# A change to a kernel

A Trainium2 kernel in raw Bass. Each change is traced through the code before it is run; then its result is given, and at the end why.

## The inputs

From the reference program:

~~~python
kernel_name = 'mk_adaln_d1_jaxref_r8_2f5bc7'
~~~

The reference program's inputs, by name, type and shape:

~~~text
L0_attn_x: float32 [16, 256, 128]
L0_attn_W_DQ: float32 [128, 32]
L0_attn_W_UQ: float32 [32, 128]
L0_attn_W_QR: float32 [32, 64]
L0_attn_W_DKV: float32 [128, 32]
L0_attn_W_UK: float32 [32, 128]
L0_attn_W_UV: float32 [32, 128]
L0_attn_W_KR: float32 [128, 4]
L0_attn_W_O: float32 [128, 128]
L0_ffn_norm_weight: float32 [128]
L0_ffn_router_weight: float32 [8, 128]
L0_ffn_gate_up_weight: float32 [8, 704, 128]
L0_ffn_down_weight: float32 [8, 128, 352]
L0_ffn_residual_alpha: float32 []
L0_c: float32 [16, 128]
L0_wmod: float32 [128, 768]
~~~

## The kernel

This version passes the check below. Parts that the changes do not touch are left out, as marked.

~~~python
import math
import numpy as np
import concourse.bass as bass
from concourse import mybir
from contextlib import ExitStack
B, S, D = 16, 256, 128
P = 128
T = S // P
H, DH, DR, DL = 16, 8, 4, 32
DQK = DH + DR
E, HID = 8, 352
HW = 3 * P
NT = B * T
NTOK = B * S
SG = 8
STATS_AFTER = {-1: 1, 0: 2, 1: 3}
LN_EPS, RMS_EPS = 1e-5, 1e-6
SCALE = 1.0 / math.sqrt(DQK)
E_HI = float(np.exp(np.float32(80.0) * np.float32(SCALE)))
E_LO = float(np.exp(np.float32(-80.0) * np.float32(SCALE)))
RG = 4
NQ = H // RG
ROWS = DH + 4 * DR
GROUP = 32
RR = H * DR + 3 * DR
STAGES = (-3, -2, -1, 0, 1, 2, 3)
VW = 32
HALF = 16
QBLK = NTOK // P + 1
QROWS = QBLK * P
DUMMY = E * QBLK
NBLK = (2 * NTOK) // P + E - 1
EARLY = 12
FIRST = 37
assert FIRST <= (EARLY * 2 * S - E * (P - 1)) // P
PAYW = D + 3
PADID = 1 << 20
C_ID, C_UT, C_ONE, C_MASK, C_TRIG = 0, 128, 256, 384, 512
C_IOTA = C_TRIG + 2 * S
C_BASE0 = C_IOTA + E
C_IDS = C_BASE0 + E
C_BLK = C_IDS + 4 * B
C_PAD = C_BLK + 1
CW = C_PAD + PAYW
W_DQ, W_DKV, W_UQR = 0, 128, 256
W_UKV = W_UQR + H * (DH + DR)
W_KR = W_UKV + 2 * H * DH
W_O = W_KR + 3 * DR
W_R = W_O + D
W_NW = W_R + E
W_AL = W_NW + 1
W_CT = W_AL + 1
WW = W_CT + B
F_Q, F_R = 0, 128
F_K = F_R + RR
F_V = F_K + 128
FW = F_V + 128
def adaln_kernel(nc, x, consts, wsmall, wmod, gup, down, out):
    fp32, bf16 = mybir.dt.float32, mybir.dt.bfloat16
    i32, u32 = mybir.dt.int32, mybir.dt.uint32
    ALU, ACT, AX = mybir.AluOpType, mybir.ActivationFunctionType, mybir.AxisListType
    queue = nc.dram_tensor("queue", [(DUMMY + 1) * P, PAYW], fp32).ap()
    ydram = nc.dram_tensor("ydram", [2 * NTOK, D], fp32).ap()
    qdram = nc.dram_tensor("qdram", [2, ROWS, RG, NQ, S], fp32).ap()
    kdram = nc.dram_tensor("kdram", [2, DH, RG, NQ, S], fp32).ap()
    krope = nc.dram_tensor("krope", [2, 4 * DR, NQ, S], fp32).ap()
    modrow = nc.dram_tensor("modrow", [B, 4 * D], fp32).ap()
    ctx = ExitStack()
    with ctx:
        def sb(name, shape, dt=fp32):
            return ctx.enter_context(nc.sbuf_tensor(name, shape, dt))
        def sem(name):
            return ctx.enter_context(nc.semaphore(name))
# ... lines 74 to 77 left out
        gu = sb("gu", [P, E * 2 * HID])
        dn = sb("dn", [P, E * 3 * D])
# ... lines 80 to 108 left out
        at = sb("at", [P, T, H * DH])
# ... lines 110 to 138 left out
        SC = ctx.enter_context(nc.psum_tensor("SC", [P, RG, 512], fp32))
        OB, FA, FB, BK = (ctx.enter_context(nc.psum_tensor(n, [P, 512], fp32)) for n in ("OB", "FA", "FB", "BK"))
# ... lines 141 to 154 left out
        DMA = 16
        def need(eng, sm, value):
            if isinstance(value, int) and value <= 0:
                return
            eng.wait_ge(sm, value)
        def apart(eng):
            eng.wait_ge(s["cst_in"], DMA)
        def schedule(emit):
            for i in range(-3, B):
                emit(i, *[0 <= i - behind < B for behind in STAGES])
        def batches(i):
            return [i - behind for behind in STAGES]
        def par(b):
            return b % 2
        def half(b):
            return b // 2
        def xtile(b, t=0, n=T):
            return slice((b * T + t) * D, (b * T + t + n) * D)
        def col(b):
            return slice(b, b + 1)
        NE1 = E - 1
        XBUF = 12
        DEEP = 3
# ... lines 178 to 184 left out
        gw = sb("gw", [P, NE1])
        bf_ = sb("bf_", [P, 4])
        bi = sb("bi", [P, 2, 2], i32)
        done = sb("done", [P, E])
        ends = sb("ends", [P, E])
        xb = sb("xb", [P, XBUF, PAYW])
        xTs = sb("xTs", [P, DEEP, P])
        sg = sb("sg", [P, 2, HW])
        hidT = sb("hidT", [P, DEEP, HW])
        wgu = sb("wgu", [P, 2, 2, HW])
        ysb = sb("ysb", [P, XBUF, D])
        gba = stq[:, :, :, :].rearrange("p a j n -> p (a j n)").rearrange("p (b d) -> p b d", d=D)
        NCH = 8
        TCH = NT // NCH
        ybuf = [pt[:, 2 * n:2 * n + 2, :, :].rearrange("p j i c -> p (j i c)") for n in range(2)]
        GUB, XP, YP = (SC[:, 0:2, :], SC[:, 2:4, :]), FA, OB
        SUMS = {1: FA, 3: FB, 5: BK, 7: OB}
        names2 = """table_step table_ready pad_ready padded z_wgu wgu_ready gba_in xt_done xts_ready gu_done
            sg_ready hid_ready y_done y_ready yin0 yin1 yin2 yin3 yin4 yin5 yin6 yin7
            sum0 sum1 sum2 sum3 out_done""".split()
        s.update({n: sem(n) for n in names2})
        xb_in = [sem(f"xb_in{n}") for n in range(XBUF)]
        yscat = [sem(f"yscat{n}") for n in range(XBUF)]
        def slot(b):
            return b % XBUF
        def uses(b):
            return b // XBUF
        REGS = 4
        def listed(b, kind):
            j, part = (b, 0) if b < FIRST else (b - FIRST, 1)
            return bi[j:j + 1, part, kind:kind + 1]
        def expert_registers(eng):
            experts = [eng.alloc_register(f"expert{n}") for n in range(REGS)]
            def load(b):
                if b >= NBLK:
                    return
                if b in (0, FIRST):
                    need(eng, s["table_ready"], 1 + (b == FIRST))
                eng.reg_load([experts[b % REGS]], listed(b, 0))
            def expert(b):
                return nc.snap(experts[b % REGS]).with_bounds(min_val=0, max_val=E - 1)
            return load, expert
        block = ctx.enter_context(nc.Block())
        @block.sync
        def _(sp):
            xv = x.rearrange("b (t p) d -> p (b t) d", p=P)
            xs = xall[:, :].rearrange("p (n d) -> p n d", d=D)
            sp.dma_start(xs[:, 0:8, :], xv[:, 0:8, :]).then_inc(s["x_in0"], DMA)
            sp.dma_start(ws[:, :], wsmall).then_inc(s["ws_in"], DMA)
            sp.dma_start(wm[:, :], wmod).then_inc(s["wm_in"], DMA)
            sp.dma_start(cst[:, :], consts).then_inc(s["cst_in"], DMA)
            for n in range(1, 4):
                sp.dma_start(xs[:, 8 * n:8 * n + 8, :], xv[:, 8 * n:8 * n + 8, :]).then_inc(s["x_in"], DMA)
            sp.dma_start(gu[:, :], gup).then_inc(s["w_in"], DMA)
            sp.wait_ge(s["mrow_ready"], 1)
            sp.dma_start(modrow, mrow[:, :]).then_inc(s["modrow_out"], DMA)
# ... lines 241 to 243 left out
            def load_bc(a):
                apart(sp)
                need(sp, s["h2_ready"], a - 1)
                src = modrow[col(a), 0:3 * D].to_broadcast([P, 3 * D])
                sp.dma_start(bc[:, par(a), :], src).then_inc(bc_in[par(a)], DMA)
            def section(dram, f, first, rows):
                return dram[par(f)][first:first + rows].rearrange("r i j n -> (r i j) n")
            def keys_out(f):
                need(sp, s["cont_ready"], f + 1)
                need(sp, stk_in[par(f)], half(f) * (DMA * 2 * RG))
                sp.dma_start(section(kdram, f, 0, DH), cont[:, par(f), 1, :]).then_inc(s["k_out"], DMA)
                need(sp, s["rope_ready"], f + 1)
                for c in range(2):
                    rows = krope[par(f)][2 * DR * c:2 * DR * (c + 1)]
                    src = rope[H * DR + DR * c:H * DR + DR * c + 2 * DR, par(f), c:c + 1, :]
                    sp.dma_start(rows, src.to_broadcast([2 * DR, NQ, S])).then_inc(s["k_out"], DMA)
            def queries_out(f):
                need(sp, stq_in[par(f)], half(f) * (DMA * RG))
                sp.dma_start(section(qdram, f, 0, DH), cont[:, par(f), 0, :]).then_inc(s["q_out"], DMA)
                for n in range(2):
                    rows = section(qdram, f, DH + 2 * DR * n, 2 * DR).rearrange("(c p) n -> p c n", c=2)
                    sp.dma_start(rows, rope[0:H * DR, par(f), :, :]).then_inc(s["q_out"], DMA)
            def keys_in(v):
                need(sp, s["k_out"], 3 * DMA * (v + 1))
                need(sp, s["sc_done"], NQ * v - NQ)
                for i in range(RG):
                    sp.dma_start(stk[GROUP * i:GROUP * i + DH, par(v), :, :], kdram[par(v)][:, i])\
                      .then_inc(stk_in[par(v)], DMA)
                    sp.dma_start(stk[GROUP * i + DH:GROUP * i + ROWS, par(v), :, :], krope[par(v)])\
                      .then_inc(stk_in[par(v)], DMA)
            def stack(dram, dst, arrived, written, f):
                need(sp, s[written], 3 * DMA * (f + 1))
                need(sp, s["sc_done"], NQ * f - NQ)
                for i in range(RG):
                    sp.dma_start(dst[GROUP * i:GROUP * i + ROWS, par(f), :, :], dram[par(f)][:, i])\
                      .then_inc(arrived[par(f)], DMA)
            def emit(i, pre, front, vproj, attn, back, norm, route):
# ... lines 281 to 290 left out
                if 4 <= i < 8:
                    part = slice((i - 4) * (E // 4) * (3 * D), (i - 3) * (E // 4) * (3 * D))
                    sp.dma_start(dn[:, part], down[:, part]).then_inc(s["w_in"], DMA)
            schedule(emit)
            def load(b):
                _, rows = nc.values_load_multi_w_load_instructions(
                    listed(b, 1), engines=[mybir.EngineType.SP], min_val=0, max_val=DUMMY * P)
                need(sp, yscat[slot(b)], uses(b) * DMA)
                sp.dma_start(xb[:, slot(b), :], queue[bass.ds(rows[0], P), :]).then_inc(xb_in[slot(b)], DMA)
            def pad(e):
                _, rows = nc.values_load_multi_w_load_instructions(
                    padi[0:1, e:e + 1], engines=[mybir.EngineType.SP], min_val=0, max_val=DUMMY * P - P)
                sp.dma_start(queue[bass.ds(rows[0], P), :], cst[:, C_PAD:C_PAD + PAYW]).then_inc(s["padded"], DMA)
            def queues_begun():
                sp.wait_ge(scat[0], EARLY // 2 * 4 * DMA)
                sp.wait_ge(scat[1], EARLY // 2 * 4 * DMA)
            def queues_written():
                sp.wait_ge(scat[0], B // 2 * 4 * DMA)
                sp.wait_ge(scat[1], B // 2 * 4 * DMA)
                sp.wait_ge(s["dummy_out"], DMA)
                sp.wait_ge(s["padded"], E * DMA)
            sp.wait_ge(s["table_ready"], 1)
            queues_begun()
            for b in range(3):
                load(b)
            load_bc(B - 1)
            for b in range(3, 22):
                load(b)
            sp.wait_ge(s["pad_ready"], 1)
            for e in range(E):
                load(22 + e)
# ... lines 322 to 325 left out
            gb_rows = modrow[:, 3 * D:4 * D].rearrange("(o b) d -> o b d", o=1)
            sp.dma_start(gba[:, :, :], gb_rows.to_broadcast([P, B, D])).then_inc(s["gba_in"], DMA)
            sp.wait_ge(s["table_ready"], 2)
            queues_written()
            for b in range(FIRST, NBLK):
                load(b)
            for n in range(XBUF):
                sp.wait_ge(yscat[n], (NBLK - n + XBUF - 1) // XBUF * DMA)
            yv = ydram.rearrange("(k n p) d -> p k n d", p=P, k=2)
            ov = out.rearrange("b (t p) d -> p (b t) d", p=P)
# ... lines 336 to 346 left out
        def _(pe):
# ... lines 348 to 350 left out
            mm(OB[:, 0:B], wm[:, 0:D], scT[:, :], start=True, stop=True)
            mm(OB[:, B:2 * B], wm[:, D:2 * D], scT[:, :], start=True, stop=True).then_inc(s["mod_done"], 1)
            mm(BK[0:B, 0:4 * D], scT[:, :], wm[:, 2 * D:6 * D], start=True, stop=True).then_inc(s["mod_done"], 1)
            pe.wait_ge(s["cst_in"], DMA)
            def fold():
                pe.wait_ge(s["ws_in"], DMA)
                mm(FA[:, 0:F_K - 3 * DR], ws[0:DL, W_DQ:W_DQ + P], ws[0:DL, W_UQR:W_UKV], start=True, stop=True)
                mm(FB[:, 0:2 * H * DH], ws[0:DL, W_DKV:W_DKV + P], ws[0:DL, W_UKV:W_KR], start=True, stop=True)\
                    .then_inc(s["fold_done"], 1)
            fold()
            def scores(a, j):
                if j == 0:
                    need(pe, stq_in[par(a)], (half(a) + 1) * (DMA * RG))
                    need(pe, stk_in[par(a)], (half(a) + 1) * (DMA * 2 * RG))
                need(pe, s["exp_done"], NQ * a + j)
                for kt in range(T):
                    for i in range(RG):
                        at_ = slice(GROUP * i, GROUP * i + ROWS)
                        last = mm(SC[:, i, kt * S:S + kt * P], stk[at_, par(a), j, kt * P:(kt + 1) * P],
                                  stq[at_, par(a), j, kt * P:S], start=True, stop=True)
                last.then_inc(s["sc_done"], 1)
            def modulation_left():
                pe.wait_ge(s["modt_ready"], 1)
                pe.wait_ge(s["mrow_ready"], 1)
                pe.wait_ge(s["bf_ready"], 2)
            def values(a, j):
                need(pe, s["clip_done"], NQ * a + (j + 1))
                if j == 0:
                    need(pe, s["v_ready"], a + 1)
                    need(pe, s["o_ready"], a)
                    if a == 0:
                        modulation_left()
                g, hf = j // 2, j % 2
                for kt in range(T):
                    for i in range(RG):
                        n = hf * (H // 2) + g * RG + i
                        last = mm(OB[VW * i:VW * i + VW, g * S + kt * P:(g + 1) * S],
                                  va[:, par(a), kt, n * VW:(n + 1) * VW], pt[:, j, i, kt * S:S + kt * P],
                                  start=(kt == 0 and hf == 0), stop=(kt == 1 and hf == 1))
                last.then_inc(s["pv_done"], 1)
            def ranks(q):
                need(pe, s["tot_ready"], q + 1)
                R = FB[:, 0:3 * E]
                mm(R[:, 0:E], ut_bf[:, :], tot[:, 0:E], start=True, stop=True)
                mm(R[:, E:2 * E], ut_bf[:, :], tot[:, E:2 * E], start=True, stop=False)
                mm(R[:, E:2 * E], one_bf[:, :], tot[:, 0:E], start=False, stop=True)
                mm(R[:, 2 * E:3 * E], one_bf[:, :], tot[:, 0:E], start=True, stop=False)
                mm(R[:, 2 * E:3 * E], one_bf[:, :], tot[:, E:2 * E], start=False, stop=True)\
                    .then_inc(s["rank_done"], 1)
            def outputs_back(r):
                need(pe, s["o_ready"], r + 1)
                need(pe, s["x2_ready"], r)
                for t in range(T):
                    for n in range(2):
                        last = nc.tensor.transpose(BK[:, (2 * t + n) * P:(2 * t + n + 1) * P],
                                                   ot[:, n, t * P:(t + 1) * P], ident)
                last.then_inc(s["ot_done"], 1)
            def normed_across(u, bank):
                need(pe, s["h2_ready"], u + 1)
                need(pe, s["h2ts_ready"], u)
                for t in range(T):
                    last = nc.tensor.transpose(bank[:, t * P:(t + 1) * P], h2[:, t, :], ident)
                last.then_inc(s["h2t_done"], 1)
            def attended_across(r):
                need(pe, s["norm_done"], r + 1)
                for t in range(T):
                    last = nc.tensor.transpose(BK[:, t * P:(t + 1) * P], at[:, t, :], ident)
                last.then_inc(s["at_done"], 1)
            def logits(u):
                need(pe, s["h2ts_ready"], u + 1)
                for t in range(T):
                    last = mm(FB[:, t * E:(t + 1) * E], h2Ts[:, t * P:(t + 1) * P],
                              ws[:, W_R:W_R + E], start=True, stop=True)
                last.then_inc(s["lg_done"], 1)
            def project(r):
                need(pe, s["ats_ready"], r + 1)
                need(pe, s["wog_ready"], r + 1)
                for t in range(T):
                    last = mm(BK[:, S + t * D:S + (t + 1) * D], aTs[:, t * P:(t + 1) * P], wog[:, :],
                              start=True, stop=True)
                last.then_inc(s["wo_done"], 1)
            def across(b):
                need(pe, xb_in[slot(b)], (uses(b) + 1) * DMA)
                need(pe, s["xts_ready"], b)
                if b == 0:
                    need(pe, s["h2ts_ready"], B - 2)
                nc.tensor.transpose(XP[:, 0:P], xb[:, slot(b), 0:D], ident).then_inc(s["xt_done"], 1)
            def emit(i, pre, front, vproj, attn, back, norm, route):
                g, f, v, a, r, u, q = batches(i)
# ... lines 440 to 475 left out
                if vproj:
                    if front:
                        need(pe, s["rope_ready"], f + 1)
                    else:
                        need(pe, s["rope_ready"], v + 1)
                        need(pe, s["bank_free"], q + 1)
                    for t in range(T):
                        last = mm(FB[:, t * P:(t + 1) * P], hT[:, par(v), t * P:(t + 1) * P],
                                  wf[:, F_V:F_V + P], start=True, stop=True)
                    last.then_inc(s["v_done"], 1)
                if norm:
# ... lines 487 to 495 left out
                if norm:
                    if vproj:
                        need(pe, s["v_ready"], v + 1)
                    else:
                        need(pe, s["bank_free"], q + 1)
                    logits(u)
                if back:
                    project(r)
                if attn:
                    values(a, 1)
            schedule(emit)
            load_expert, expert = expert_registers(pe)
            def gate_up(b):
                need(pe, s["wgu_ready"], b + 1)
                need(pe, s["xts_ready"], b + 1)
                need(pe, s["hid_ready"], b - 1)
                if b == 0:
                    need(pe, s["exp_done"], NQ * B)
                for n in range(2):
                    for c in range(3):
                        last = mm(GUB[b % 2][:, n, c * P:(c + 1) * P], wgu[:, b % 2, n, c * P:(c + 1) * P],
                                  xTs[:, b % DEEP, :], start=True, stop=True)
                last.then_inc(s["gu_done"], 1)
            def down_(b):
                need(pe, s["hid_ready"], b + 1)
                need(pe, s["y_ready"], b)
                if b == 0:
                    need(pe, s["o_ready"], B)
                e = expert(b)
                for n in range(3):
                    last = mm(YP[:, 0:D], hidT[:, b % DEEP, n * P:(n + 1) * P],
                              dn[:, bass.ds(e * (3 * D) + n * D, D)], start=(n == 0), stop=(n == 2))
                last.then_inc(s["y_done"], 1)
            def last_batches(n):
                if n == 0:
                    outputs_back(15)
                if n == 1:
                    need(pe, s["bank_free"], 14)
                    normed_across(14, FB)
                if n == 2:
                    attended_across(15)
                if n == 3:
                    project(15)
                    logits(14)
                if n == 5:
                    ranks(14)
                if n == 8:
                    need(pe, s["bank_free"], 15)
                    normed_across(15, FB)
                if n == 9:
                    logits(15)
                if n == 11:
                    ranks(15)
# ... lines 549 to 574 left out
        def _(act):
            af = nc.scalar.activation
            act.wait_ge(s["ws_in"], DMA)
            af(scT[:, :], ws[:, W_CT:W_CT + B], ACT.Silu).then_inc(s["sil_ready"], 1)
            def exps(a, j):
                need(act, s["sc_done"], NQ * a + (j + 1))
                need(act, s["pv_done"], NQ * a + (j - 3))
                af(pt[:, j, :, 0:S + P], SC[:, :, 0:S + P], ACT.Exp, scale=SCALE).then_inc(s["exp_done"], 1)
            def copy_out(r):
                need(act, s["pv_done"], NQ * r + NQ)
                need(act, s["ot_done"], r)
                af(ot[:, :, :].rearrange("p g n -> p (g n)"), OB[:, :], ACT.Copy).then_inc(s["o_ready"], 1)
            def normalise(g):
                groups = {0: 1, SG // T: 2, SG // T + 2: NT // SG}
                if g in groups:
                    act.wait_ge(s["shift1_ready"], groups[g])
                need(act, s["xT_done"], g)
                for t in range(T):
                    cols = slice(g * T + t, g * T + t + 1)
                    last = af(xn[:, t * D:(t + 1) * D], xall[:, xtile(g, t, 1)], ACT.Identity,
                              scale=rstd1[:, cols], bias=shift1[:, cols])
                last.then_inc(s["xn_ready"], 1)
            def odds(q):
                need(act, s["dif_ready"], q + 1)
                af(ex[:, par(q), :], dif[:, par(q), :], ACT.Exp).then_inc(s["ex_ready"], 1)
            def squares(u):
                need(act, s["h2_ready"], u + 1)
                need(act, s["ve3_ready"], u)
                for t in range(T):
                    need(act, s["ss_ready"], 2 * u + t)
                    af(sqj[:, :], h2[:, t, :], ACT.Square, scale=D ** -0.5, accum_out=ss[:, t:t + 1])\
                        .then_inc(s["ss_ready"], 1)
            def normed_in(u, bank):
                need(act, s["h2t_done"], u + 1)
                need(act, s["lg_done"], u)
                af(h2Ts[:, :], bank[:, 0:S], ACT.Copy).then_inc(s["h2ts_ready"], 1)
            def attended_in(r):
                need(act, s["at_done"], r + 1)
                need(act, s["wo_done"], r)
                af(aTs[:, :], BK[:, 0:S], ACT.Copy).then_inc(s["ats_ready"], 1)
            def queue_rows(u):
                need(act, s["rstd3_ready"], u + 1)
                need(act, scat[par(u)], half(u) * (DMA * 4))
                for t in range(T):
                    last = af(pl[:, par(u), t, :, 0:D], h2[:, t:t + 1, :].to_broadcast([P, 2, D]), ACT.Copy,
                              scale=rstd3[:, t:t + 1])
                last.then_inc(s["pl_ready"], 1)
            load_expert, expert = expert_registers(act)
            def scaled(b):
                need(act, s["gu_done"], b - 1)
                af(wgu[:, b % 2, :, 0:HID],
                   gu[:, bass.ds(expert(b) * (2 * HID), 2 * HID)].rearrange("p (n h) -> p n h", n=2), ACT.Copy,
                   scale=ws[:, W_NW:W_NW + 1]).then_inc(s["wgu_ready"], 1)
            def gates(b):
                need(act, s["gu_done"], b + 1)
                need(act, s["hid_ready"], b - 1)
                af(sg[:, b % 2, :], GUB[b % 2][:, 0, 0:HW], ACT.Silu).then_inc(s["sg_ready"], 1)
            def emit(i, pre, front, vproj, attn, back, norm, route):
                g, f, v, a, r, u, q = batches(i)
                if front:
                    if i == -2:
                        act.wait_ge(s["modt_ready"], 1)
                    need(act, s["xT_done"], f + 1)
                    need(act, s["v_done"], f - 1)
                    af(hT[:, par(f), :], FA[:, 0:S], ACT.Identity, scale=ca1T[:, col(f)], bias=saT[:, col(f)])\
                        .then_inc(s["hT_ready"], 1)
                if attn:
# ... lines 642 to 648 left out
                if front:
                    need(act, s["cont_done"], f + 1)
                    need(act, s["q_out"], 3 * DMA * (f - 1))
                    need(act, s["k_out"], 3 * DMA * (f - 1))
                    af(cont[:, par(f), :, :].rearrange("p c n -> p (c n)"), FA[:, :], ACT.Copy)\
                        .then_inc(s["cont_ready"], 1)
                if route:
# ... lines 656 to 660 left out
                if vproj:
# ... lines 662 to 665 left out
                    for hf in range(2):
                        cols = slice(hf * (H // 2) * VW, (hf + 1) * (H // 2) * VW)
                        dst = va[:, par(v), :, cols].rearrange("p t (h w) -> p t h w", w=VW)
                        last = af(dst[:, :, :, hf * HALF:hf * HALF + DH],
                                  FB[:, 0:S].rearrange("p (t f h v) -> p t f h v", t=T, f=2, v=DH)[:, :, hf], ACT.Copy)
                    last.then_inc(s["v_ready"], 1)
                if norm:
                    normed_in(u, FA)
                if a == B - 1:
                    act.wait_ge(s["w_in"], 5 * DMA)
                    act.wait_ge(s["z_wgu"], 1)
                    load_expert(0)
                    load_expert(1)
                    scaled(0)
                if back:
                    attended_in(r)
                if a == B - 1:
                    scaled(1)
                if attn:
                    exps(a, 3)
# ... lines 686 to 688 left out
            def last_batches(n):
                if n == 1:
                    squares(14)
                    normed_in(14, FB)
                if n == 2:
                    attended_in(15)
                if n == 3:
                    queue_rows(14)
                if n == 8:
                    squares(15)
                    normed_in(15, FB)
                if n == 13:
                    queue_rows(15)
# ... lines 702 to 713 left out
        def _(dve):
            V = nc.vector
            tt, ts, stt, cp = V.tensor_tensor, V.tensor_scalar, V.scalar_tensor_tensor, V.tensor_copy
            def stats(m):
# ... lines 718 to 725 left out
                tt(dm1[:, :], st[:, :, 1], st[:, :, 4], ALU.subtract)
                tt(va_, st[:, :, 2], st[:, :, 5], ALU.add).then_inc(s["stat_step"], 1)
                need(dve, s["stat_step"], m * 2 + 1)
                ts(me, me, -0.5, None, ALU.mult)
# ... lines 730 to 756 left out
            for src, dst in ((0, 0), (3, 3)):
# ... lines 758 to 765 left out
                stt(out=mrow[:, dst * D:(dst + 1) * D], in0=mabs[:, :], scalar=0.5, in1=msgn[:, :],
                    op0=ALU.max, op1=ALU.mult).then_inc(s["mod_step" if dst == 0 else "mrow_ready"], 1)
                step += 3
            def clip(a, j):
                need(dve, s["exp_done"], NQ * a + (j + 1))
                diag = pt[:, j, :, :].rearrange("p i (n c) -> p (i n) c", c=2 * P)[:, :, 0:P]
                mask = cst[:, C_MASK:C_MASK + P].rearrange("p (o c) -> p o c", o=1).to_broadcast([P, 2 * RG, P])
                stt(out=diag, in0=diag, scalar=E_LO, in1=mask, op0=ALU.max, op1=ALU.min)
                off = pt[:, j, :, P:2 * P]
                ts(off, off, E_LO, E_HI, ALU.max, ALU.min).then_inc(s["clip_done"], 1)
            def residual(u):
                need(dve, s["ve2_ready"], u)
                need(dve, s["wo_done"], u + 1)
                tt(xall[:, xtile(u)], BK[:, S:S + T * D], xall[:, xtile(u)], ALU.add).then_inc(s["x2_ready"], 1)
            def second_stats(u):
                need(dve, s["x2_ready"], u + 1)
                for t in range(T):
                    last = V.bn_stats(st2[:, t, :], xall[:, xtile(u, t, 1)])
                last.then_inc(s["st2_ready"], 1)
                need(dve, s["st2_ready"], u + 1)
                for t in range(T):
                    last = V.bn_aggr(mv2[:, t, :], st2[:, t, :])
                last.then_inc(s["mv2_ready"], 1)
            def centre(u):
                need(dve, s["mv2_ready"], u + 1)
                need(dve, bc_in[par(u)], (half(u) + 1) * DMA)
                for t in range(T):
                    last = stt(out=t1[:, t, :], in0=xall[:, xtile(u, t, 1)], scalar=mv2[:, t, 0:1],
                               in1=bc[:, par(u), D:2 * D], op0=ALU.subtract, op1=ALU.mult)
                last.then_inc(s["t1_ready"], 1)
            def modulate(u):
                need(dve, s["t1_ready"], u + 1)
                need(dve, s["rstd2_ready"], u + 1)
                need(dve, s["pl_ready"], u)
                for t in range(T):
                    last = stt(out=h2[:, t, :], in0=t1[:, t, :], scalar=rstd2[:, t:t + 1],
                               in1=bc[:, par(u), 2 * D:3 * D], op0=ALU.mult, op1=ALU.add)
                last.then_inc(s["h2_ready"], 1)
# ... lines 804 to 823 left out
            def places(q):
                need(dve, s["rank_done"], q + 1)
                rank = FB[:, 0:3 * E]
                tt(pos[:, :, :], rank[:, 0:T * E].rearrange("p (t e) -> p t e", e=E),
                   base[:, :].rearrange("p (o e) -> p o e", o=1).to_broadcast([P, T, E]), ALU.add)\
                    .then_inc(s["pos_ready"], 1)
            def counts(q):
                need(dve, s["pos_ready"], q + 1)
                tt(base[:, :], FB[:, 2 * E:3 * E], base[:, :], ALU.add).then_inc(s["bank_free"], 1)
            def margins(q):
                need(dve, s["ex_ready"], q - 1)
                need(dve, s["rstd3_ready"], q + 1)
                need(dve, s["mx_ready"], q + 1)
                for t in range(T):
                    last = stt(out=dif[:, par(q), t:t + 1], in0=mx[:, t, 1:2], scalar=mx[:, t, 0:1],
                               in1=rstd3[:, t:t + 1], op0=ALU.subtract, op1=ALU.mult)
                last.then_inc(s["dif_ready"], 1)
            def own_places(q):
                need(dve, s["oh_ready"], q + 1)
                tt(pd[:, :, :, :], oh[:, par(q), :, :, :],
                   pos[:, :, :].rearrange("p t (o e) -> p t o e", o=1).to_broadcast([P, T, 2, E]), ALU.mult)\
                    .then_inc(s["pd_ready"], 1)
            heads = BK[:, :].rearrange("p (m w) -> p m w", w=HALF)
            def sums(r):
                need(dve, s["ot_done"], r + 1)
                need(dve, s["at_done"], r)
                V.reciprocal(rden[:, :], heads[:, :, DH]).then_inc(s["rden_ready"], 1)
            def attended(r):
                need(dve, s["rden_ready"], r + 1)
                tt(at[:, :, :].rearrange("p t (m w) -> p (t m) w", w=DH), heads[:, :, 0:DH],
                   rden[:, :].rearrange("p (m o) -> p m o", o=1).to_broadcast([P, T * H, DH]), ALU.mult)\
                    .then_inc(s["norm_done"], 1)
            def shares(q):
                need(dve, s["ex_ready"], q + 1)
                ts(den[:, :], ex[:, par(q), :], 1.0, None, ALU.add).then_inc(s["den_ready"], 1)
# ... lines 859 to 871 left out
            def chain(ins):
                steps[0] += 1
                ins.then_inc(s["table_step"], 1)
                dve.wait_ge(s["table_step"], steps[0])
            J = cst[:, C_BLK:C_BLK + 1]
            def block_ends():
                chain(V.tensor_tensor_scan(bend[:, :], cst[:, C_ONE:C_ONE + E], nbf[:, :], 0.0, ALU.mult, ALU.add))
                chain(ts(wrow[:, :], nbf[:, :], -1.0, float(QBLK), ALU.mult, ALU.add))
            def block_experts():
                chain(ts(ge[:, :], bend[:, :], J, None, ALU.is_le))
                chain(V.tensor_reduce(bf_[:, 0:1], ge[:, 0:NE1], AX.X, ALU.add))
            def block_rows():
                chain(tt(gw[:, :], ge[:, 0:NE1], wrow[:, 0:NE1], ALU.mult))
                chain(V.tensor_reduce(bf_[:, 1:2], gw[:, :], AX.X, ALU.add))
            def first_counts():
                dve.wait_ge(s["bank_free"], EARLY)
                chain(tt(cnti[:, :], base[:, :], cst[:, C_BASE0:C_BASE0 + E], ALU.subtract))
            def first_blocks():
                chain(ts(cnti[:, :], cnti[:, :], P.bit_length() - 1, None, ALU.arith_shift_right))
                chain(cp(nbf[:, :], cnti[:, :]))
            def first_table():
                cp(bi[:, 0, 0:1], bf_[:, 0:1])
                ts(bi[:, 0, 1:2], bf_[:, 1:2], J, float(P), ALU.add, ALU.mult).then_inc(s["table_ready"], 1)
            def first_done():
                chain(ts(ends[:, :], bend[:, :], float(FIRST), None, ALU.min))
                cp(done[:, 0:1], ends[:, 0:1])
                chain(tt(done[:, 1:E], ends[:, 1:E], ends[:, 0:NE1], ALU.subtract))
            def left_counts():
                chain(ts(cnti[:, :], cnt[:, :], float(P - 1), None, ALU.add))
                chain(ts(cnti[:, :], cnti[:, :], P.bit_length() - 1, None, ALU.arith_shift_right))
            def left_blocks():
                chain(cp(nbf[:, :], cnti[:, :]))
                chain(tt(nbf[:, :], nbf[:, :], done[:, :], ALU.subtract))
            def left_weights():
                chain(tt(ends[:, 0:NE1], done[:, 1:E], done[:, 0:NE1], ALU.subtract))
                chain(tt(wrow[:, 0:NE1], wrow[:, 0:NE1], ends[:, 0:NE1], ALU.add))
            def left_rows():
                chain(ts(bf_[:, 1:2], bf_[:, 1:2], done[:, 0:1], J, ALU.add, ALU.add))
                chain(ts(bf_[:, 2:3], bf_[:, 1:2], -1.0, float(DUMMY), ALU.mult, ALU.add))
            def left_table():
                chain(stt(out=bf_[:, 3:4], in0=bf_[:, 2:3], scalar=ge[:, NE1:E], in1=bf_[:, 1:2],
                          op0=ALU.mult, op1=ALU.add))
                cp(bi[:, 1, 0:1], bf_[:, 0:1])
                ts(bi[:, 1, 1:2], bf_[:, 3:4], float(P), None, ALU.mult).then_inc(s["table_ready"], 1)
            def taken(b):
                need(dve, s["xt_done"], b + 1)
                need(dve, s["gu_done"], b - DEEP + 1)
                cp(xTs[:, b % DEEP, :], XP[:, 0:P]).then_inc(s["xts_ready"], 1)
                need(dve, yscat[slot(b)], uses(b) * DMA)
                ts(ysb[:, slot(b), :], xb[:, slot(b), 0:D], xb[:, slot(b), D + 2:D + 3], None, ALU.mult)\
                    .then_inc(s["own_ready"], 1)
            def emit(i, pre, front, vproj, attn, back, norm, route):
                g, f, v, a, r, u, q = batches(i)
                if norm:
                    residual(u)
                if back:
                    clip(r, 3)
# ... lines 929 to 975 left out
                if norm:
                    choose(u)
                if i in STATS_AFTER:
                    dve.wait_ge(s["x_in"], 3 * DMA)
                    stats(STATS_AFTER[i])
            schedule(emit)
            def hidden(b):
                need(dve, s["sg_ready"], b + 1)
                need(dve, s["y_done"], b - DEEP + 1)
                tt(hidT[:, b % DEEP, :], sg[:, b % 2, :], GUB[b % 2][:, 1, 0:HW], ALU.mult).then_inc(s["hid_ready"], 1)
            def weighted(b):
                need(dve, s["y_done"], b + 1)
                need(dve, s["own_ready"], b + 1)
                stt(out=ysb[:, slot(b), :], in0=YP[:, 0:D], scalar=xb[:, slot(b), D:D + 1],
                    in1=ysb[:, slot(b), :], op0=ALU.mult, op1=ALU.add).then_inc(s["y_ready"], 1)
            def last_batches(n):
                if n == 0:
                    modulate(14)
                if n == 1:
                    sums(15)
                    attended(15)
                if n == 2:
                    shares(13)
                    weights(13)
                if n == 3:
                    residual(15)
                    second_stats(15)
                if n == 4:
                    choose(14)
                if n == 5:
                    places(14)
                    counts(14)
                    centre(15)
                if n == 6:
                    margins(14)
                    own_places(14)
                if n == 7:
                    modulate(15)
                if n == 9:
                    first_done()
                if n == 10:
                    choose(15)
                    shares(14)
                    weights(14)
                if n == 11:
                    places(15)
                    counts(15)
                    dve.wait_ge(s["bank_free"], B)
                    cp(padi[:, :], base[0:1, :]).then_inc(s["pad_ready"], 1)
                    chain(tt(cnt[:, :], base[:, :], cst[:, C_BASE0:C_BASE0 + E], ALU.subtract))
                if n == 12:
                    margins(15)
                    left_counts()
                if n == 13:
                    need(dve, s["dest_ready"], 15)
                    own_places(15)
                    left_blocks()
                if n == 15:
                    block_ends()
                    left_weights()
                if n == 16:
                    block_experts()
                    block_rows()
                if n == 17:
                    left_rows()
                    left_table()
                if n == 18:
                    shares(15)
                    weights(15)
# ... lines 1045 to 1050 left out
            places(13)
            counts(13)
            centre(14)
            taken(2)
            own_places(13)
            hidden(0)
            for n in range(NBLK + 1):
                if n + 3 < NBLK:
                    taken(n + 3)
                if n + 1 < NBLK:
                    hidden(n + 1)
                if n >= 1:
                    weighted(n - 1)
                last_batches(n)
            dve.wait_ge(s["gba_in"], DMA)
            dve.wait_ge(s["x2_ready"], B)
            bch = TCH // T
            for n in range(NCH):
                c0, c1 = n * TCH * D, (n + 1) * TCH * D
                if n in SUMS:
                    dve.wait_ge(s["sum0"], n // 2 + 1)
                    both = SUMS[n][:, :]
                else:
                    dve.wait_ge(s[f"yin{n}"], 2 * DMA)
                    tt(ybuf[0][:, c0:c1], ybuf[0][:, c0:c1], ybuf[1][:, c0:c1], ALU.add).then_inc(s["sum1"], 1)
                    dve.wait_ge(s["sum1"], n // 2 + 1)
                    both = ybuf[0][:, c0:c1]
                for m in range(bch):
                    part = slice(m * T * D, (m + 1) * T * D)
                    last = tt(ybuf[1][:, c0:c1][:, part].rearrange("p (t d) -> p t d", d=D),
                              both[:, part].rearrange("p (t d) -> p t d", d=D),
                              gba[:, n * bch + m:n * bch + m + 1, :].to_broadcast([P, T, D]), ALU.mult)
                last.then_inc(s["sum2"], 1)
                dve.wait_ge(s["sum2"], n + 1)
                tt(xall[:, c0:c1], xall[:, c0:c1], ybuf[1][:, c0:c1], ALU.add).then_inc(s["sum3"], 1)
        @block.gpsimd
        def _(pool):
            G = nc.gpsimd
# ... lines 1089 to 1093 left out
            def finish_stats(m):
                grp = slice(m * SG, (m + 1) * SG)
                pool.wait_ge(s["mv1_ready"], m + 1)
                G.tensor_tensor(rstd1[:, grp], var1[:, grp], mhalf[:, 0:SG], ALU.pow).then_inc(s["rstd1_ready"], 1)
                pool.wait_ge(s["rstd1_ready"], m + 1)
                G.tensor_tensor(shift1[:, grp], nmean1[:, grp], rstd1[:, grp], ALU.mult)\
                    .then_inc(s["shift1_ready"], 1)
            finish_stats(0)
            pool.wait_ge(s["shift1_ready"], 1)
            G.memset(wgu[:, :, :, HID:HW], 0.0).then_inc(s["z_wgu"], 1)
            G.memset(va[:, :, :, :], 0.0).then_inc(s["z_va"], 1)
            pool.wait_ge(s["z_va"], 1)
            for hf in range(2):
                heads = va[:, :, :, hf * (H // 2) * VW:(hf + 1) * (H // 2) * VW].rearrange("p a t c -> p (a t) c")
                last = G.memset(heads.rearrange("p n (h w) -> p n h w", w=VW)[:, :, :, hf * HALF + DH], 1.0)
            last.then_inc(s["z_va"], 1)
            pool.wait_ge(s["z_va"], 2)
            def second_root(u):
                need(pool, s["mv2_ready"], u + 1)
                G.tensor_tensor(ve2[:, :], mv2[:, :, 1], epst[:, 0:T], ALU.add).then_inc(s["ve2_ready"], 1)
                need(pool, s["ve2_ready"], u + 1)
                need(pool, s["h2_ready"], u)
                G.tensor_tensor(rstd2[:, :], ve2[:, :], mhalf[:, 0:T], ALU.pow).then_inc(s["rstd2_ready"], 1)
            def gated_projection(r):
                need(pool, bc_in[par(r)], (half(r) + 1) * DMA)
                need(pool, s["wo_done"], r)
                G.tensor_tensor(wog[:, :], ws[:, W_O:W_O + D], bc[:, par(r), 0:D], ALU.mult)\
                    .then_inc(s["wog_ready"], 1)
            def result_rows(q):
                need(pool, s["pl_ready"], q + 1)
                ids = cst[:, C_IDS + 2 * T * q:C_IDS + 2 * T * (q + 1)]
                G.tensor_copy(pl[:, par(q), :, :, D + 1].bitcast(i32),
                              ids.bitcast(i32).rearrange("p (t k) -> p t k", k=2)).then_inc(s["id_ready"], 1)
# ... lines 1127 to 1139 left out
            def shares_of(q):
                need(pool, s["w_ready"], q + 1)
                need(pool, s["root3_ready"], q + 1)
                G.tensor_tensor(pl[:, par(q), :, :, D], wts[:, :, :],
                                alpha[:, :].rearrange("p (t k) -> p t k", t=1).to_broadcast([P, T, 2]), ALU.mult)
                own = root3[:, par(q), :].rearrange("p (t k) -> p t k", k=1).to_broadcast([P, T, 2])
                G.tensor_tensor(pl[:, par(q), :, :, D + 2], wts[:, :, :], own, ALU.mult)\
                    .then_inc(s["cols_ready"], 1)
            def send(q, n):
                if n == 0:
                    shares_of(q)
                    need(pool, s["dest_ready"], q + 1)
                    need(pool, s["id_ready"], q + 1)
                    need(pool, s["cols_ready"], q + 1)
                G.indirect_dma_start(queue, bass.IndirectOffsetOnAxis(dest[:, par(q), n:n + 1], 0),
                                     pl[:, par(q), n // 2, n % 2, :], None).then_inc(scat[par(q)], DMA)
# ... lines 1156 to 1178 left out
            def results_out(b):
                need(pool, s["y_ready"], b + 1)
                pool.reg_add(bound, below, 1)
                G.indirect_dma_start(ydram, bass.IndirectOffsetOnAxis(xb[:, slot(b), D + 1:D + 2].bitcast(u32), 0),
                                     ysb[:, slot(b), :], None, bounds_check=bound, oob_is_err=False)\
                 .then_inc(yscat[slot(b)], DMA)
            def odds(q):
                need(pool, s["dif_ready"], q + 1)
                G.tensor_tensor(ex[:, par(q), :], ebase[:, :], dif[:, par(q), :], ALU.pow).then_inc(s["ex_ready"], 1)
            def roots(n):
                if n == 2:
                    third_root(14)
                if n == 4:
                    second_root(15)
                if n == 9:
                    third_root(15)
            def last_batches(n):
                if n == 3:
                    send(13, 0)
                if n == 5:
                    send(13, 1)
                if n == 7:
                    send(13, 2)
                if n == 8:
                    odds(14)
                    result_rows(14)
                if n == 10:
                    send(13, 3)
                if n in (12, 14, 16, 18):
                    send(14, (n - 12) // 2)
                if n == 13:
                    odds(15)
                if n == 15:
                    result_rows(15)
                if n in (20, 22, 24, 26):
                    send(15, (n - 20) // 2)
# ... lines 1215 to 1224 left out
def host_constants():
# ... lines 1226 to 1235 left out
    c[0:RR, C_TRIG:C_TRIG + S] = cos[comp // 2]
    c[0:RR, C_TRIG + S:C_TRIG + 2 * S] = sin[comp // 2] * np.where(comp % 2, -1.0, 1.0)[:, None]
    c[:, C_IOTA:C_IOTA + E] = np.arange(E)
    c[:, C_BASE0:C_BASE0 + E] = np.arange(E) * QROWS
    for t in range(T):
        for k in range(2):
            for b in range(B):
                c[:, C_IDS + 2 * (T * b + t) + k] = (k * NTOK + b * S + t * P + p).astype(np.int32).view(np.float32)
    c[:, C_BLK] = p
    c[:, C_PAD + D + 1] = np.full(P, PADID, np.int32).view(np.float32)
    return c
def host_layout(a):
    w = np.zeros((P, WW), np.float32)
    def grouped(m, rows):
        return m.reshape(DL, NQ, RG, rows).transpose(0, 3, 2, 1).reshape(DL, H * rows)
    w[0:DL, W_DQ:W_DQ + D] = a["L0_attn_W_DQ"].T
    w[0:DL, W_DKV:W_DKV + D] = a["L0_attn_W_DKV"].T
    w[0:DL, W_UQR:W_UQR + H * DH] = grouped(a["L0_attn_W_UQ"], DH)
    w[0:DL, W_UQR + H * DH:W_UKV] = grouped(a["L0_attn_W_QR"], DR)
    w[0:DL, W_UKV:W_UKV + H * DH] = grouped(a["L0_attn_W_UK"], DH)
    uv = a["L0_attn_W_UV"].reshape(DL, 2, 2, RG, DH)
    w[0:DL, W_UKV + H * DH:W_KR] = uv.transpose(0, 2, 1, 3, 4).reshape(DL, H * DH)
    w[:, W_KR:W_KR + 3 * DR] = a["L0_attn_W_KR"][:, [0, 1, 2, 3, 1, 0, 3, 2, 0, 1, 2, 3]]
    w[:, W_O:W_O + D] = a["L0_attn_W_O"].reshape(2, 2, RG, DH, D).transpose(0, 2, 1, 3, 4).reshape(H * DH, D)
    w[:, W_R:W_R + E] = a["L0_ffn_router_weight"].T
    w[:, W_NW] = a["L0_ffn_norm_weight"]
    w[:, W_AL] = a["L0_ffn_residual_alpha"]
    w[:, W_CT:W_CT + B] = a["L0_c"].T
    gup = np.ascontiguousarray(a["L0_ffn_gate_up_weight"].transpose(2, 0, 1).reshape(P, E * 2 * HID))
    dn = np.zeros((E, 3 * P, D), np.float32)
    dn[:, 0:HID, :] = a["L0_ffn_down_weight"].transpose(0, 2, 1)
    dn = np.ascontiguousarray(dn.reshape(E, 3, P, D).transpose(2, 0, 1, 3).reshape(P, E * 3 * D))
    return w, gup, dn
def kernel(**inputs):
    import concourse.bacc as bacc
    from concourse.bass_utils import run_bass_kernel_spmd
    a = {k: np.asarray(v) for k, v in inputs.items()}
    w, gup, dn = host_layout(a)
    arrays = {"x": np.ascontiguousarray(a["L0_attn_x"]), "consts": host_constants(), "wsmall": w,
              "wmod": np.ascontiguousarray(a["L0_wmod"]), "gup": gup, "down": dn}
    nc = bacc.Bacc("TRN2", target_bir_lowering=False, num_devices=1)
    args = [nc.dram_tensor(n, v.shape, mybir.dt.float32, kind="ExternalInput").ap() for n, v in arrays.items()]
    out = nc.dram_tensor("out", (B, S, D), mybir.dt.float32, kind="ExternalOutput").ap()
    adaln_kernel(nc, *args, out)
    r = run_bass_kernel_spmd(nc, [arrays], core_ids=[0])
    return r.results[0]["out"]
~~~

## The check

Each version is built for the chip and then run in the instruction-level simulator with its race detector on. The run must end, and the outputs must be finite and agree with the reference within bounds. A version can fail by a data race, a semaphore race, a deadlock, NaN or inf, wrong values, a read of memory that it has not written, or a refusal by the build. The simulator fills memory that was never written with NaN and refuses most reads of bytes that still belong to an earlier tile.

## Change 1, to the kernel above

~~~diff
--- before.py
+++ after.py
@@ -191,7 +191,7 @@
         xTs = sb("xTs", [P, DEEP, P])
         sg = sb("sg", [P, 2, HW])
         hidT = sb("hidT", [P, DEEP, HW])
-        wgu = sb("wgu", [P, 2, 2, HW])
+        wgu = sb("wgu", [P, 2, 2 * HID])
         ysb = sb("ysb", [P, XBUF, D])
         gba = stq[:, :, :, :].rearrange("p a j n -> p (a j n)").rearrange("p (b d) -> p b d", d=D)
         NCH = 8
@@ -199,7 +199,7 @@
         ybuf = [pt[:, 2 * n:2 * n + 2, :, :].rearrange("p j i c -> p (j i c)") for n in range(2)]
         GUB, XP, YP = (SC[:, 0:2, :], SC[:, 2:4, :]), FA, OB
         SUMS = {1: FA, 3: FB, 5: BK, 7: OB}
-        names2 = """table_step table_ready pad_ready padded z_wgu wgu_ready gba_in xt_done xts_ready gu_done
+        names2 = """half_done part_ready table_step table_ready pad_ready padded z_hid wgu_ready gba_in xt_done xts_ready gu_done
             sg_ready hid_ready y_done y_ready yin0 yin1 yin2 yin3 yin4 yin5 yin6 yin7
             sum0 sum1 sum2 sum3 out_done""".split()
         s.update({n: sem(n) for n in names2})
@@ -224,6 +224,8 @@
             def expert(b):
                 return nc.snap(experts[b % REGS]).with_bounds(min_val=0, max_val=E - 1)
             return load, expert
+        def side(b):
+            return slice(P // 2 * (b % 2), P // 2 * (b % 2 + 1))
         block = ctx.enter_context(nc.Block())
         @block.sync
         def _(sp):
@@ -505,16 +507,27 @@
                     values(a, 1)
             schedule(emit)
             load_expert, expert = expert_registers(pe)
+            def last_half(b):
+                return mm(GUB[1][side(b), 1, 2 * P:HW], wgu[:, b % 2, 5 * P:2 * HID], xTs[:, b % DEEP, :],
+                          start=True, stop=True)
             def gate_up(b):
                 need(pe, s["wgu_ready"], b + 1)
                 need(pe, s["xts_ready"], b + 1)
-                need(pe, s["hid_ready"], b - 1)
+                if b % 2:
+                    need(pe, s["hid_ready"], b - 1)
+                else:
+                    need(pe, s["part_ready"], b - 1)
                 if b == 0:
                     need(pe, s["exp_done"], NQ * B)
-                for n in range(2):
-                    for c in range(3):
-                        last = mm(GUB[b % 2][:, n, c * P:(c + 1) * P], wgu[:, b % 2, n, c * P:(c + 1) * P],
-                                  xTs[:, b % DEEP, :], start=True, stop=True)
+                if b % 2:
+                    last_half(b - 1)
+                    last_half(b).then_inc(s["half_done"], 1)
+                for c in range(5):
+                    last = mm(GUB[b % 2][:, c // 3, c % 3 * P:(c % 3 + 1) * P], wgu[:, b % 2, c * P:(c + 1) * P],
+                              xTs[:, b % DEEP, :], start=True, stop=True)
+                if b % 2 == 0 and b == NBLK - 1:
+                    need(pe, s["hid_ready"], b)
+                    last = last_half(b)
                 last.then_inc(s["gu_done"], 1)
             def down_(b):
                 need(pe, s["hid_ready"], b + 1)
@@ -622,8 +635,9 @@
             load_expert, expert = expert_registers(act)
             def scaled(b):
                 need(act, s["gu_done"], b - 1)
-                af(wgu[:, b % 2, :, 0:HID],
-                   gu[:, bass.ds(expert(b) * (2 * HID), 2 * HID)].rearrange("p (n h) -> p n h", n=2), ACT.Copy,
+                if b % 2 == 0:
+                    need(act, s["half_done"], b // 2)
+                af(wgu[:, b % 2, :], gu[:, bass.ds(expert(b) * (2 * HID), 2 * HID)], ACT.Copy,
                    scale=ws[:, W_NW:W_NW + 1]).then_inc(s["wgu_ready"], 1)
             def gates(b):
                 need(act, s["gu_done"], b + 1)
@@ -673,7 +687,6 @@
                     normed_in(u, FA)
                 if a == B - 1:
                     act.wait_ge(s["w_in"], 5 * DMA)
-                    act.wait_ge(s["z_wgu"], 1)
                     load_expert(0)
                     load_expert(1)
                     scaled(0)
@@ -916,6 +929,8 @@
             def taken(b):
                 need(dve, s["xt_done"], b + 1)
                 need(dve, s["gu_done"], b - DEEP + 1)
+                if b >= DEEP:
+                    need(dve, s["half_done"], (b - DEEP) // 2 + 1)
                 cp(xTs[:, b % DEEP, :], XP[:, 0:P]).then_inc(s["xts_ready"], 1)
                 need(dve, yscat[slot(b)], uses(b) * DMA)
                 ts(ysb[:, slot(b), :], xb[:, slot(b), 0:D], xb[:, slot(b), D + 2:D + 3], None, ALU.mult)\
@@ -982,7 +997,18 @@
             def hidden(b):
                 need(dve, s["sg_ready"], b + 1)
                 need(dve, s["y_done"], b - DEEP + 1)
-                tt(hidT[:, b % DEEP, :], sg[:, b % 2, :], GUB[b % 2][:, 1, 0:HW], ALU.mult).then_inc(s["hid_ready"], 1)
+                if b == 0:
+                    need(dve, s["z_hid"], 1)
+                tt(hidT[:, b % DEEP, 0:2 * P], sg[:, b % 2, 0:2 * P], GUB[b % 2][:, 1, 0:2 * P], ALU.mult)
+                tt(hidT[64:96, b % DEEP, 2 * P:HW], sg[64:96, b % 2, 2 * P:HW], GUB[b % 2][96:P, 0, 2 * P:HW], ALU.mult)                    .then_inc(s["part_ready"], 1)
+                if b % 2:
+                    hidden_half(b - 1)
+                if b % 2 or b == NBLK - 1:
+                    hidden_half(b)
+            def hidden_half(b):
+                need(dve, s["gu_done"], b + 1)
+                tt(hidT[0:64, b % DEEP, 2 * P:HW], sg[0:64, b % 2, 2 * P:HW], GUB[1][side(b), 1, 2 * P:HW],
+                   ALU.mult).then_inc(s["hid_ready"], 1)
             def weighted(b):
                 need(dve, s["y_done"], b + 1)
                 need(dve, s["own_ready"], b + 1)
@@ -1100,7 +1126,7 @@
                     .then_inc(s["shift1_ready"], 1)
             finish_stats(0)
             pool.wait_ge(s["shift1_ready"], 1)
-            G.memset(wgu[:, :, :, HID:HW], 0.0).then_inc(s["z_wgu"], 1)
+            G.memset(hidT[:, :, 2 * P:HW], 0.0).then_inc(s["z_hid"], 1)
             G.memset(va[:, :, :, :], 0.0).then_inc(s["z_va"], 1)
             pool.wait_ge(s["z_va"], 1)
             for hf in range(2):
@@ -1261,9 +1287,11 @@
     w[:, W_NW] = a["L0_ffn_norm_weight"]
     w[:, W_AL] = a["L0_ffn_residual_alpha"]
     w[:, W_CT:W_CT + B] = a["L0_c"].T
-    gup = np.ascontiguousarray(a["L0_ffn_gate_up_weight"].transpose(2, 0, 1).reshape(P, E * 2 * HID))
+    unit = np.concatenate([np.arange(0, 256), np.arange(288, HID), np.arange(256, 288)])
+    both = np.concatenate([unit, HID + np.arange(256, 288), HID + np.arange(0, 256), HID + np.arange(288, HID)])
+    gup = np.ascontiguousarray(a["L0_ffn_gate_up_weight"][:, both].transpose(2, 0, 1).reshape(P, E * 2 * HID))
     dn = np.zeros((E, 3 * P, D), np.float32)
-    dn[:, 0:HID, :] = a["L0_ffn_down_weight"].transpose(0, 2, 1)
+    dn[:, 0:HID, :] = a["L0_ffn_down_weight"].transpose(0, 2, 1)[:, unit]
     dn = np.ascontiguousarray(dn.reshape(E, 3, P, D).transpose(2, 0, 1, 3).reshape(P, E * 3 * D))
     return w, gup, dn
 def kernel(**inputs):
~~~

### Trace

1. Hunks in order.
 - `wgu` becomes `[P, 2, 2 * HID]`, 704 columns a slot instead of 768, with no padding.
 - Semaphores: `half_done` and `part_ready` are added, and `z_wgu` becomes `z_hid`.
 - `side(b)` gives partitions 0:64 for even b and 64:128 for odd b.
 - PE: `last_half` and a rewritten `gate_up`, with five full chunks into `GUB[b % 2]` and a 64-column chunk into `GUB[1]`, SC bank 3.
 - ACT: `scaled` copies 704 columns and gains a `half_done` wait; the `z_wgu` wait goes.
 - DVE: `taken` gains a `half_done` wait; `hidden` is split, with `hidden_half` added.
 - Pool: the memset moves from `wgu` to `hidT[:, :, 2 * P:HW]`.
 - Host: gate/up columns and down rows are permuted.

2. Host order. `unit` has 256 + 64 + 32 = 352 entries. `both` has 352 + 32 + 256 + 64 = 704. Chunks 0 and 1 are gate 0..255. Chunk 2 has gate 288..351 on rows 0..63, gate 256..287 on rows 64..95, and up 256..287 on rows 96..127. Chunks 3 and 4 are up 0..255, and columns 640..703 are up 288..351. The axis indexed by `both` is the 704 axis, before `transpose(2, 0, 1)`; `dn` is indexed on its HID axis after its transpose. Both are right.

3. Arithmetic in `hidden`. Columns 0:256 pair gate 0..255 with `GUB[b % 2][:, 1, 0:2 * P]`, up 0..255. `sg[64:96]` (gate 256..287) meets `GUB[b % 2][96:P, 0, 2 * P:HW]` (up 256..287). `sg[0:64]` (gate 288..351) meets `side(b)` (up 288..351). The written rows 0..95 of hidden chunk 2 are 288..351 then 256..287, which is `unit[256:352]`, so the down rows agree.

4. Are rows 96..127 of hidden chunk 2 ever NaN in `down_`? Pool zeroes all three slots and increments `z_hid`. `hidden(0)` waits for it, later DVE work follows in the FIFO, and PE waits for `hid_ready`. Zero times the zero rows of `dn` is finite. `hidT` has its own allocation, so no earlier tile owns those bytes. The `wgu` memset is not needed: `scaled` writes all 704 columns, and `5 * P:2 * HID` is 64 of them.

5. Operand legality. `last_half` has K=128, M=64, N=128, with output at partition 0 or 64, a legal column tile, inside bank 3 columns 256:384. The 32-row DVE product has an SBUF input at 64, a PSUM input at 96 and output at 64. Do unequal starts refuse it? The Trainium skill's VectorE page limits the compiler's comparison to SBUF inputs, and its hang condition needs two SBUF tensor inputs; here there is one SBUF and one PSUM input. The 64-row product also has one of each. Starts of 0, 64 and 96 with 64, 64 and 32 rows stay within 128.

6. Does `hidden_half(b - 1)` read before its matmul? Its own wait is `gu_done >= b`, yet for even b-1 the matmul runs inside `gate_up(b)`, whose count is b+1. That wait alone is too low. However, `hidden(b)` first waits `sg_ready >= b + 1`, and `gates(b)` waited `gu_done >= b + 1`. The halves are issued before the five chunks, and matmuls complete in program order. For b=1: `sg_ready` 2 follows `gu_done` 2, which follows `last_half(0)`. The suspicion closes on the `sg_ready` wait.

7. PSUM reuse. Even b writes banks 0 and 1; `part_ready >= b - 1` is met by `hidden(b-2)`, after both its reads and, through `sg_ready`, after `gates(b-2)`. b=2 needs 1, from `hidden(0)`. Odd b writes banks 2 and 3; `hid_ready >= b - 1` means the whole pair through b-2 has been read: b=3 needs 2, given by the second half of `hidden(1)`. Middle trip b=35: `hid_ready` 34 follows `hidden_half(33)`. During even `gate_up(b+1)`, DVE may still read bank 3, but PE writes only banks 0 and 1.

8. Last trip. NBLK = 64 + 7 = 71, so block 70 is even and unpaired. `gate_up(70)` writes banks 0 and 1 after `part_ready` 69, then waits `hid_ready >= 70`. `hidden(69)` yields counts 69 and 70, so bank 3 is free before `last_half(70)`. That matmul carries `gu_done` 71. `hidden(70)` takes the `b == NBLK - 1` branch and brings `hid_ready` to 71, as `down_(70)` needs.

9. SBUF reuse of `wgu` and `xTs`. `last_half(0)` reads wgu slot 0 during `gate_up(1)`; `scaled(2)` waits `half_done >= 1`, and `scaled(70)` waits 35, given by `gate_up(69)`. For odd b, `scaled(b)` has `gu_done >= b - 1`, and the half of b-2 precedes that increment. `taken(3)` overwrites block 0's xTs and waits `half_done` 1; `taken(4)` waits 1, `taken(5)` 2, and `taken(70)` 34, the pair (66, 67). Each covers block b-3.

10. `sg` and `hidT`. `gates(b)` keeps `hid_ready >= b - 1`. For even b that is `hidden_half(b-2)`, run in `hidden(b-1)`, so the late half read is covered. `hidT` slot reuse rests on `y_done >= b - 2` in `hidden(b)`, ahead of its later half. `down_(b)` waits for the half, which follows the other two products in DVE's strict FIFO. No added instruction consumes its neighbour's output on DVE.

11. Does pairing deadlock? DVE trip n runs `taken(n + 3)`, `hidden(n + 1)`, `weighted(n - 1)`. At n=0 `taken(3)` needs `gate_up(1)`; that needs `hid_ready` 0, blocks 0 and 1 taken, and `scaled(1)`, all earlier. At n=2 `taken(5)` needs `gate_up(3)`, with `hid_ready` 2 already given by `hidden(1)` in trip 0. `weighted(n - 1)` needs `down_(n - 1)`, whose pair is complete by `hidden(n)` at the latest. `scaled(4)` needs the halves in `gate_up(3)`, which need `gates(1)` and `scaled(3)`. `gates(4)` needs `hidden(3)`, hence `gates(3)`.

12. One requirement stays with the left-out tails of PE and ACT: PE must issue `gate_up(b+1)` before `down_(b)` for even b. Lines 549 to 574 and 702 to 713 are absent. The visible DVE order, with `hidden(n + 1)` ahead of `weighted(n - 1)`, fits such a one-block lead but does not prove it.

13. Semaphores. `half_done` is raised by PE only, `part_ready` and `hid_ready` by DVE only, and none is cleared. Each has one in-order producer, so no threshold can be met by a different increment. `z_hid` replaces `z_wgu` in name, memset and wait, with the old ACT wait removed too.

14. Forecast: a pass. The riskiest access is the even block's half read from bank 3, closed by `need(dve, s["sg_ready"], b + 1)` in the odd partner's `hidden`. The remaining risk is a deadlock if the unseen loop order lacks the lead of step 12.

Verdict before the run: it passes the check (chance of passing: 81 in 100).

### Result

The version passed the check. It also gave the right result on a Trainium2 chip.

## Why change 1 passed

A near version failed with a data race:

~~~text
RaceCondition: Serialization hazard (Pool instruction with Q7 core 0 writing SBUF partitions 96-111 then Pool instruction with Q7 core 6 writing SBUF partitions 96-111): the earlier instruction is Pool instruction #12 and engine Pool is only synchronized with Pool instructions through #11 when the current instruction issues; two Q7 cores both reading, or both writing, the same 16 SBUF partitions at the same time can corrupt data and hang the Pool engine (seen on trn2 hardware). Make the Pool engine wait for the earlier instruction's completion before it issues the current one.
Earlier instruction:
[cut]
~~~

From that version to this one (the hunks that bear on the fault; 6 others are left out):

~~~diff
--- before.py
+++ after.py
@@ -1124,5 +1127,5 @@
             finish_stats(0)
             pool.wait_ge(s["shift1_ready"], 1)
-            G.memset(hidT[HID - 2 * P:P, :, 2 * P:HW], 0.0).then_inc(s["z_hid"], 1)
+            G.memset(hidT[:, :, 2 * P:HW], 0.0).then_inc(s["z_hid"], 1)
             G.memset(va[:, :, :, :], 0.0).then_inc(s["z_va"], 1)
             pool.wait_ge(s["z_va"], 1)
~~~

The likeliest break shown by a run is the start partition of the Pool memset. `G.memset(hidT[:, :, 2 * P:HW], 0.0)` is followed at once by `G.memset(va[:, :, :, :], 0.0)`, with no wait between them. Both operands start at partition 0 and span 128, so each Q7 core writes the same 16 partitions in both; partitions 96-111 belong to core 6 twice.

The near version began at `HID - 2 * P` = 96. Its message names Q7 core 0 writing 96-111, then core 6 writing 96-111. The text is cut before the instructions, but these two memsets match it: cores are counted from the operand's start partition. Pool was synchronized only through #11 when the second issued. The rule comes from the message; the GPSIMD page adds that consecutive Pool instructions are no barrier between cores. The full-width form, not a wait, removes the mismatch. In the original kernel `G.memset(wgu[:, :, :, HID:HW], 0.0)` also started at 0.

The wider write also covers rows 0..95, which DVE fills later, so it has to be complete before the second product in `hidden(0)`, and `need(dve, s["z_hid"], 1)` there orders it. The pairing is kept right by `need(dve, s["sg_ready"], b + 1)`, which puts `gate_up(b)`, and so both halves, before the late reads for odd b. The chip run was right too.

The trace in hindsight. The forecast was right. Steps 6 to 9 decided it, closing the bank 3 reads, the last unpaired block and the reuse of `wgu` and `xTs`. The gap is in step 4: it treats the memset as zeroing and ordering against DVE, and never sets it beside the next Pool instruction, the `va` memset, where core ownership matters. Step 14 therefore names a different riskiest access from the one that the near run exposed. Step 12 rests on left-out PE and ACT tails; the run ended, so its possible deadlock did not occur. The chip result settles that the unequal SBUF and PSUM starts in step 5 ran correctly there.

To carry over. When a Pool memset is moved or narrowed, compare its start partition with the neighbouring Pool instructions: where both write the same 16 partitions, a start of 96 beside a start of 0 gives them to different Q7 cores, and then a completion wait or an explicit drain is needed between them.
